# A change to a kernel

A Trainium2 kernel in raw Bass for eight cores. Each change is traced through the code before it is run; then its result is given, and at the end why.

## The inputs

From the reference program:

~~~python
kernel_name = 'mk_hybrid_d1_jaxref_r8_e373a1'
~~~

The reference program's inputs, by name, type and shape, before any split over the cores:

~~~text
L0_attn_a_x: float32 [2, 1024, 128]
L0_attn_a_W_q: float32 [128, 1024]
L0_attn_a_W_k: float32 [128, 1024]
L0_attn_a_W_v: float32 [128, 1024]
L0_attn_a_content_bias: float32 [16, 64]
L0_attn_a_relative_bias: float32 [16, 64]
L0_attn_a_W_rel: float32 [64, 64]
L0_attn_a_b_rel: float32 [64]
L0_attn_a_W_o: float32 [1024, 128]
L0_attn_a_b_o: float32 [128]
L0_attn_b_w_qkv: float32 [128, 384]
L0_attn_b_b_qkv: float32 [384]
L0_attn_b_w_out: float32 [128, 128]
L0_attn_b_b_out: float32 [128]
L0_ffn_W_r: float32 [128, 128]
L0_ffn_W_k: float32 [128, 128]
L0_ffn_W_v: float32 [128, 128]
L0_ffn_mu_r: float32 [128]
L0_ffn_mu_k: float32 [128]
~~~

## The kernel

This version passes the check below. Parts that the changes do not touch are left out, as marked.

~~~python
from contextlib import ExitStack
import numpy as np
import concourse.bass as bass
from concourse import mybir
P = 128
E = 128
NB, NT = 2, 1024
CORES = 8
QUARTERS = CORES // NB
OWN = NT // QUARTERS
NQ = OWN + 1
BLK = NT // P
H, D = 16, 64
NP_ = H // 2
CH = 512
CB = CH // P
NC = NT // CH
HALO = 16
SUB = 32
WIN = SUB + 2 * HALO
# ... lines 21 to 26 stand in the diff
PARTS = 3
KROWS = PARTS * PARTS * DB
EPS = 1e-5
INF = 10000.0
# ... lines 31 to 41 stand in the diff
ALU = mybir.AluOpType
ACT = mybir.ActivationFunctionType
# ... lines 44 to 52 stand in the diff
def columns(fields):
    at, found = 0, {}
# ... lines 55 to 58 left out
def constants():
    inv = (1.0 / np.float32(10000.0) ** (np.arange(0, D, 2, dtype=np.float32) / np.float32(D))).astype(np.float32)
    angle = (np.arange(HALO, -HALO - 1, -1, dtype=np.float32)[:, None] * inv[None, :]).astype(np.float32).astype(np.float64)
    enc = np.concatenate([np.sin(angle), np.cos(angle)], -1).T
# ... lines 63 to 65 left out
    mask = np.where(ok, 0.0, -INF / SCALE).reshape(BLK, P, WIN).transpose(1, 0, 2)
    return {"enc": enc, "mask": mask, "ident": np.eye(P)}
def rotations():
    theta = (1.0 / np.float32(1250.0) ** (np.arange(0, DB // 2, dtype=np.float32) / np.float32(DB // 2))).astype(np.float32)
    angle = (np.arange(NT, dtype=np.float32)[:, None] * theta[None, :]).astype(np.float32).astype(np.float64)
    return np.repeat(np.cos(angle), 2, axis=1), np.stack([-np.sin(angle), np.sin(angle)], -1).reshape(NT, DB)
def layouts(i):
# ... lines 73 to 79 stand in the diff
    w_out = a["L0_attn_b_w_out"].reshape(NP_, 2, 1, DB, E)
# ... lines 81 to 91 stand in the diff
        "wqkv": a["L0_attn_b_w_qkv"], "wq_swap": a["L0_attn_b_w_qkv"][:, swap],
        "bkv": wide(bqkv[E:]), "bq": np.stack([bqkv[:E], bqkv[swap]], 1),
        "rot_cos": rows(cos), "rot_sin": rows(sin), "wout": w_out,
# ... lines 95 to 101 stand in the diff
        first = quarter * OWN
        at = np.maximum(np.arange(first - 1, first + OWN), 0)
# ... lines 104 to 111 left out
def need(eng, semaphore, n):
    if n > 0:
        eng.wait_ge(semaphore, n)
def program(nc, ins, out_dram, xn_dram, rel_dram, key_dram, rotated_dram):
    ctx = ExitStack()
    with ctx:
        def sb(name, shape, dt=F32):
            return ctx.enter_context(nc.sbuf_tensor(name, shape, dt))
        def sem(name):
            return ctx.enter_context(nc.semaphore(name))
        def sems(text):
            return [sem(name) for name in text.split()]
        ps = ctx.enter_context(nc.psum_tensor("ps", [P, 8, 512], F32))
        x_tok = sb("x_tok", [P, BLK, E])
        ident = sb("ident", [P, P])
        mask = sb("mask", [P, BLK, WIN])
        band_at, band_w = columns(BAND)
        rest_at, rest_w = columns(REST)
        fold_at, fold_w = columns(FOLD)
        value_at, value_w = columns(VALUE)
        band = sb("band", [P, band_w])
        rest_in = sb("rest_in", [P, rest_w])
        wq, wk, cb_pair = (band[:, band_at[n]] for n in ("wq", "wk", "cb_pair"))
# ... lines 135 to 138 left out
        eps, one = sb("eps", [P, 1]), sb("one", [P, 1])
        ones = sb("ones", [D, P])
# ... lines 141 to 143 left out
        stat = sb("stat", [P, BLK, 6])
        mv = sb("mv", [P, BLK, 2])
        lnv = sb("lnv", [P, BLK])
        rstd = sb("rstd", [P, BLK])
        mx = sb("mx", [P, 2, CB * 2])
        tot = sb("tot", [P, 2, CB * 2])
# ... lines 150 to 156 stand in the diff
        kt = sb("kt", [P, 2, 2, CK])
        sm = sb("sm", [P, 2, CB, 2, WIN])
        pr = sb("pr", [P, 2, CB, 2, WIN])
        pt = sb("pt", [P, NP_, CH])
# ... lines 161 to 176 stand in the diff
        idle_late = mask[:].rearrange("p k w -> p (k w)")[:, 0:CH // 2].bitcast(BF16)
        kbuf = sb("kbuf", [P, 3 * CH + PARTS * CH // 2])
        kf, kneg, krest = (kbuf[:, k * CH:(k + 1) * CH].rearrange("p (k e) -> p k e", e=E) for k in range(3))
        kparts = kbuf[:, 3 * CH:].bitcast(BF16).rearrange("p (s t) -> p s t", s=PARTS)
        g_rel = kbuf[:, 0:RELW]
# ... lines 182 to 192 stand in the diff
            "p (s h k a d) -> p s h k a d", s=2, h=2, k=BLK, a=DB)
        r_buf = arena[:].rearrange("p (s h k t) -> p s h k t", s=2, h=2, k=BLK)
# ... lines 195 to 204 left out
        sel = wvo[:].rearrange("p h e -> p (h e)")[:, 0:HB * PARTS * KROWS // 2].bitcast(BF16).rearrange(
            "p (h s r) -> p h s r", h=HB, s=PARTS)
        o_t = fbuf[:, 7 * CH:7 * CH + QSEL * E]
# ... lines 208 to 215 stand in the diff
        guard_stored, xn_stored = sems("guard_stored xn_stored")
# ... lines 217 to 225 stand in the diff
         pv_ps, ze_ev, zo_ev, y_ps, x1_done) = sems(
            "q_ps q_ev k_ps k_ev s_ps s_added mx_done sub_done exp_done sum_done rec_done norm_done pt_ps pt_ev "
            "pv_ps ze_ev zo_ev y_ps x1_done")
        (f_st, f_mv, f_ln, f_rstd, f_xh, f_tps, f_tev, f_prevd, f_mixd, f_kps, f_rps, f_relu, f_sq, f_abs, f_exp, f_l1, f_ls, f_sig,
         f_vps, f_gate, f_out) = sems(
# ... lines 231 to 244 left out
        CLEARED = 10
# ... lines 246 to 250 left out
        STEPS = [(k, 0) for k in range(CB)] + [(k, 1) for k in range(CB)]
        NS = len(STEPS)
        def step_view(v, par):
            k, half = STEPS[v]
# ... lines 255 to 257 left out
        NA, ND = len(A_UNITS), len(D_UNITS)
# ... lines 259 to 298 stand in the diff
                    sp.wait_ge(signal, u + 1)
                    dst = key_parts(u, part, [[n * P, HB], [HB * n * P, DB], [1, n * P]])
                    sp.dma_start(dst, kparts[:, part, 0:n * P]).then_inc(key_stored[u], 16)
# ... lines 302 to 304 left out
            def load_keys(u):
                first, n, _, tokens = unit_rows(u)
                sp.wait_ge(key_stored[u], 16 * PARTS)
                for a in range(PARTS):
                    src = key_parts(u, 0, [[HB * n * P, PARTS * DB], [n * P, HB], [1, n * P]])
# ... lines 310 to 320 left out
            for pair in range(NP_):
                src = rotated_dram[pair * 2 * DB:(pair + 1) * 2 * DB, :].unsqueeze(1).broadcast_to([2 * DB, DB, NQ])
                sp.dma_start(rqx[:, pair, :], src).then_inc(rot_in, 16)
            sp.wait_ge(f_out, LAST)
            sp.dma_start(out_dram, out_sb).then_inc(out_stored, 16)
            sp.wait_ge(out_stored, 16)
        @block.gpsimd
        def _(pool):
            g = nc.gpsimd
            for view in (relkey, xT[:, 0:HALO], xT[:, HALO + NT:], zeros[:], fx[:, 0:1], x3[:, 0:1]):
                g.memset(view, 0.0).then_inc(cleared, 1)
            for view in (ones[:], one[:]):
                g.memset(view, 1.0).then_inc(cleared, 1)
            def prepare_weights():
                g.wait_ge(rest_loaded, 16)
                g.tensor_scalar(mu_rest[:], R["mu"], -1.0, 1.0, ALU.mult, ALU.add).then_inc(weights_ready, 1)
                g.wait_ge(weights_ready, 1)
                for k, w in enumerate((R["wr_t"], R["wk_t"])):
                    g.tensor_scalar(mixed_w[:, k, 0, :], w, R["mu"][:, k:k + 1], None, ALU.mult)
                    ins_ = g.tensor_scalar(mixed_w[:, k, 1, :], w, mu_rest[:, k:k + 1], None, ALU.mult)
# ... lines 341 to 349 stand in the diff
                g.wait_ge(mx_done, n + 1)
                g.tensor_tensor(v, v, mx[:, n % 2].unsqueeze(2).broadcast_to([P, CB * 2, WIN]), ALU.subtract).then_inc(sub_done, 1)
            def norm(n):
                v = pr[:, n % 2].rearrange("p k h w -> p (k h) w")
                g.wait_ge(rec_done, n + 1)
                g.tensor_tensor(v, v, rtot[:, n % 2].unsqueeze(2).broadcast_to([P, CB * 2, WIN]), ALU.mult).then_inc(norm_done, 1)
            def rotation(u):
# ... lines 357 to 359 left out
                src = kf[:, at].rearrange("p k (h d) -> p k h d", d=DB)
# ... lines 361 to 377 left out
            def turn_queries():
# ... lines 379 to 388 left out
                g.tensor_tensor(q_rot, q_rot, q_turn, ALU.add).then_inc(qp_rot, 1)
            def gather(pair):
                g.wait_ge(z_ev, pair + 1)
                if pair == 0:
                    g.wait_ge(rot_in, 16 * NP_)
# ... lines 394 to 412 stand in the diff
            g.wait_ge(y_ps, 4)
            g.wait_ge(ident_loaded, 16)
            g.memset(sel, 0.0).then_inc(sel_ready, 1)
            g.wait_ge(sel_ready, 1)
            for part in range(PARTS):
                rows = slice(part * PARTS * DB, (part + 1) * PARTS * DB)
                ins_ = g.tensor_scalar(sel[:, :, part, rows].rearrange("p h (b d) -> p h b d", d=DB),
# ... lines 420 to 437 left out
        def _(pe):
            t = nc.tensor
            def stay_warm(idle, n, bank):
# ... lines 441 to 478 stand in the diff
                need(t, q_ev, n)
                t.matmul(ps[:, 0, :], wq[:, p * P:(p + 1) * P], xT[:, HALO + c * CH:HALO + (c + 1) * CH], start=True, stop=True).then_inc(q_ps, 1)
                need(t, k_ev, n)
                for k in range(2):
                    mm = t.matmul(ps[:, 1 + k, 0:KH], wk[:, p * P:(p + 1) * P], xT[:, c * CH + k * KH:c * CH + (k + 1) * KH],
                                  start=True, stop=True)
                mm.then_inc(k_ps, 1)
            def scores(c, p):
                n = c * NP_ + p
# ... lines 488 to 498 stand in the diff
                t.wait_ge(norm_done, n + 1)
                need(t, pt_ev, n)
# ... lines 501 to 510 stand in the diff
                k, half = STEPS[v]
                need(t, ze_ev, n - 1)
                need(t, zo_ev, n - 1)
                for w in range(P // SUB):
                    win = k * (P // SUB) + w
                    for par in range(2):
                        rows = slice(par * WIN, (par + 1) * WIN)
# ... lines 518 to 587 left out
            def project_queries():
                t.wait_ge(x3_sel, QUARTERS)
                for k, w in enumerate((R["wqkv"][:, 0:E], R["wq_swap"])):
# ... lines 591 to 616 stand in the diff
                            t.wait_ge(rest_loaded, 16)
                        if c == 1 and p == NP_ - 1:
                            t.wait_ge(win_in[c], 32)
                            t.wait_ge(pt_ev, c * NP_ + NP_ // 2)
                            t.wait_ge(k_ev, NC * NP_)
                            weigh_values(c, 0)
                        turn_probs(c, p - 2)
                    if c == 1 and p in BEHIND:
# ... lines 625 to 639 stand in the diff
                    weigh_values(c, 0)
                    t.wait_ge(q_ev, NP_ + 2)
                    t.wait_ge(k_ev, NP_ + 2)
                else:
                    turn_mid(0)
                    t.wait_ge(s_added, NC * NP_)
# ... lines 646 to 833 left out
        def _(act):
            a = nc.scalar
            a.preload_act_table_set("natural_log_exp_and_others")
            a.wait_ge(fold_loaded, 16)
            a.wait_ge(relkey_ps, 1)
            a.wait_ge(cleared, CLEARED)
            for h in range(2):
                rows = slice(h * D, (h + 1) * D)
# ... lines 842 to 867 stand in the diff
                a.wait_ge(sub_done, n + 1)
                need(a, pt_ps, n - 1)
                a.activation(pr[:, p % 2], sm[:, p % 2], ACT.Exp, scale=SCALE).then_inc(exp_done, 1)
            def evac_probs(c, p):
                a.wait_ge(pt_ps, c * NP_ + p + 1)
# ... lines 873 to 879 stand in the diff
                a.copy(step_view(v, 0), ps[:, STEP_BANKS[c][v % 2], :].rearrange("p (w g t) -> p w g t", g=NP_ // 2, t=SUB)).then_inc(ze_ev, 1)
            def rstd_of(u, mv_s, ln_s, rstd_s):
# ... lines 882 to 884 left out
                a.activation(lnv[:, at], mv[:, at, 1], ACT.Ln, bias=eps[:, 0:1]).then_inc(ln_s, 1)
# ... lines 886 to 920 left out
            def split_high(u):
# ... lines 922 to 925 left out
                a.copy(kparts[:, 0, 0:n * P], ps[:, UNIT_BANKS[u][1], 0:n * P]).then_inc(b_hi, 1)
            def split_mid(u):
                first, n, at, _ = unit_rows(u)
# ... lines 929 to 951 stand in the diff
                        evac_even(c, 0)
# ... lines 953 to 1057 left out
            a.activation(ee, ee, ACT.Exp).then_inc(f_sig, 1)
        @block.vector
        def _(dve):
            d = nc.vector
            d.memset(idle_early, 0.0).then_inc(idle_zeroed, 1)
# ... lines 1063 to 1111 stand in the diff
            def total(c, p):
                n = c * NP_ + p
                d.wait_ge(exp_done, n + 1)
                d.tensor_reduce(tot[:, p % 2, :], pr[:, p % 2].rearrange("p k h w -> p (k h) w"), AX.X, ALU.add).then_inc(sum_done, 1)
# ... lines 1116 to 1118 left out
            def evac_odd(c, v):
                d.wait_ge(pv_ps, c * NS + v + 1)
                need(d, y_ps, 2 * c)
                d.tensor_copy(step_view(v, 1), ps[:, STEP_BANKS[c][v % 2] + 1, :].rearrange("p (w g t) -> p w g t", g=NP_ // 2, t=SUB)).then_inc(zo_ev, 1)
            X1_OF = [(0, 2), (2, 3), (3, 4)]
            def first_sum(u):
# ... lines 1125 to 1132 stand in the diff
                    d.tensor_tensor(x1[:, in_chunk], blocks(ps[:, Y_BANKS[half % 2], 0:2 * P]), x_tok[:, 2 * half:2 * half + 2, :],
                                    ALU.add).then_inc(x1_done, 1)
                d.wait_ge(x1_done, X1_OF[u][1])
                stats(u, lambda k: x1[:, at.start + k, :], f_st, f_mv)
            def stats(u, src, st_s, mv_s):
                first, n, _, _ = unit_rows(u)
                for k in range(n):
                    ins_ = d.bn_stats(stat[:, first + k, :], src(k))
                ins_.then_inc(st_s, 1)
                d.wait_ge(st_s, u + 1)
                for k in range(n):
                    ins_ = d.bn_aggr(mv[:, first + k, :], stat[:, first + k, :])
# ... lines 1145 to 1239 left out
            for c in range(NC):
                if c == 1:
                    first_sum(0)
                for p in range(NP_ + 1):
# ... lines 1244 to 1248 left out
                    if (c, p) == (1, NP_):
# ... lines 1250 to 1255 stand in the diff
                        if p == 1:
# ... lines 1257 to 1358 left out
            d.tensor_tensor(out_sb, s4[:, own], x4[:, 1:], ALU.add).then_inc(f_out, 1)
def kernel(**inputs):
# ... lines 1361 to 1363 left out
    maps = layouts(inputs)
# ... lines 1365 to 1371 stand in the diff
    r = run_bass_kernel_spmd(nc, maps, core_ids=list(range(CORES)))
    parts = [np.asarray(r.results[c]["out"]).transpose(1, 0, 2).reshape(OWN, E) for c in range(CORES)]
    return np.concatenate(parts, 0).reshape(NB, NT, E)
~~~

## The check

Each version is built for the chip and then run in the instruction-level simulator with its race detector on. The run must end, and the outputs must be finite and agree with the reference within bounds. A version can fail by a data race, a semaphore race, a deadlock, NaN or inf, wrong values, a read of memory that it has not written, or a refusal by the build. The simulator fills memory that was never written with NaN and refuses most reads of bytes that still belong to an earlier tile. The race detector takes semaphore waits and drains, with what follows from them, as order. Queue order serves between TensorE's matmuls and transposes, except in the row-tile case below; on another engine it does not order a compute instruction's write after an earlier compute instruction's read, whatever the distance. It also counts as data races, when nothing orders them, two engines on one PSUM bank and 32-partition quadrant, reads included; two matmuls from different row tiles of one tiling mode into one bank and quadrant; and two Pool instructions in which different Q7 cores both read or both write the same 16 partitions, the cores being counted from each operand's start partition. A wait on an engine's compute instruction covers its earlier compute instructions. Most reads of SBUF or PSUM bytes last written under another tensor's name are refused, padding included.

## Change 1, to the kernel above

~~~diff
--- before.py
+++ after.py
@@ -21,6 +21,9 @@
 NW = CH // SUB
 DELTAS = 2 * HALO + 1
 RELW = DELTAS * H
+HALVES = 2
+HH = H // HALVES
+HALFW = DELTAS * HH
 CK = CH + 2 * HALO
 KH = CK // 2
 HB, DB = 16, 8
@@ -31,11 +34,12 @@
 SCALE = 1.0 / float(np.sqrt(np.float32(H * D)))
 UNITS = [(0, 4), (4, 2), (6, 2)]
 UNIT_BANKS = [(3, 4), (0, 1), (2, 3)]
-R_BANKS = (2, 4, 6, 0, 3, 0, 5, 3)
-HEADS_FIRST = 4
+R_BANKS = ((2, 5, 0, 1), (6, 3, 4, 5))
+R_LATE = {4: 3, 5: 0, 6: 5, 7: 3}
+AHEAD = (4, 2)
 STEP_BANKS = ((5, 0), (0, 5))
 Y_BANKS = (4, 7)
-WARM_START = 12
+WARM_START = (5, 3, 2)
 WARM_TAIL = (6, 2, 12, 4, 3)
 WARM_END = (2, 14, 3, 3)
 QSEL = 3
@@ -44,9 +48,9 @@
 AX = mybir.AxisListType
 F32 = mybir.dt.float32
 BF16 = mybir.dt.bfloat16
-FOLD = [("wq_t", NP_ * E), ("w_rel", P), ("enc", DELTAS), ("rb_t", H), ("brel", 1)]
+FOLD = [("w_rel", P), ("enc", DELTAS), ("rb_t", H), ("brel", 1)]
 BAND = [("wq", H * D), ("wk", H * D), ("cb_pair", NP_)]
-VALUE = [("wv_t", H * E), ("wo", H * E)]
+VALUE = [("wv_t", NP_ * E), ("wo", NP_ * E)]
 REST = [("bo", E), ("bout", E), ("wr_t", E), ("wk_t", E), ("wv2_t", E), ("mu", 2), ("wqkv", 3 * E), ("wq_swap", E),
         ("bkv", 2 * E), ("bq", 2), ("rot_cos", BLK * DB), ("rot_sin", BLK * DB), ("wout", NP_ * E),
         ("cos_q", NQ), ("sin_q", NQ), ("mine", QUARTERS), ("has_prev", 1)]
@@ -73,7 +77,7 @@
     a = {k: np.asarray(v) for k, v in i.items()}
     const = {k: v.astype(np.float32) for k, v in constants().items()}
     cos, sin = (t.astype(np.float32) for t in rotations())
-    heads_t = lambda w: w.reshape(E, H, D).transpose(2, 1, 0).reshape(D, H * E)
+    pairs_t = lambda w: w.reshape(E, NP_, P).transpose(2, 1, 0).reshape(P, NP_ * E)
     rows = lambda t: t.reshape(BLK, P, DB).transpose(1, 0, 2).reshape(P, BLK * DB)
     wide = lambda v: np.broadcast_to(v, (P, v.shape[-1]))
     swap = np.arange(E).reshape(-1, 2)[:, ::-1].reshape(-1)
@@ -81,11 +85,10 @@
     w_out = np.broadcast_to(w_out, (NP_, 2, DB, DB, E)).reshape(NP_, P, E).transpose(1, 0, 2).reshape(P, NP_ * E)
     bqkv = a["L0_attn_b_b_qkv"]
     whole = {
-        "wq_t": a["L0_attn_a_W_q"].reshape(E, NP_, P).transpose(2, 1, 0).reshape(P, NP_ * E),
         "w_rel": np.tile(a["L0_attn_a_W_rel"], (2, 2)), "enc": np.tile(const["enc"], (2, 1)),
         "rb_t": np.tile(a["L0_attn_a_relative_bias"].T, (2, 1)), "brel": np.tile(a["L0_attn_a_b_rel"][:, None], (2, 1)),
         "wq": a["L0_attn_a_W_q"], "wk": a["L0_attn_a_W_k"], "cb_pair": a["L0_attn_a_content_bias"].reshape(NP_, P).T,
-        "wv_t": heads_t(a["L0_attn_a_W_v"]), "wo": a["L0_attn_a_W_o"].reshape(H, D, E).transpose(1, 0, 2).reshape(D, H * E),
+        "wv_t": pairs_t(a["L0_attn_a_W_v"]), "wo": a["L0_attn_a_W_o"].reshape(NP_, P, E).transpose(1, 0, 2).reshape(P, NP_ * E),
         "bo": wide(a["L0_attn_a_b_o"]), "bout": wide(a["L0_attn_b_b_out"]),
         "wr_t": a["L0_ffn_W_r"].T, "wk_t": a["L0_ffn_W_k"].T, "wv2_t": a["L0_ffn_W_v"].T,
         "mu": np.stack([a["L0_ffn_mu_r"], a["L0_ffn_mu_k"]], 1),
@@ -95,7 +98,7 @@
     }
     pack = lambda fields, of: np.concatenate([of[name] for name, _ in fields], 1)
     shared = {"fold": pack(FOLD, whole), "band": pack(BAND, whole), "value": pack(VALUE, whole),
-              "ident": const["ident"], "mask": const["mask"]}
+              "wq_t": pairs_t(a["L0_attn_a_W_q"]), "ident": const["ident"], "mask": const["mask"]}
     maps = []
     for core in range(CORES):
         b, quarter = divmod(core, QUARTERS)
@@ -150,7 +153,7 @@
         rtot = sb("rtot", [P, 2, CB * 2])
         wvo = sb("wvo", [P, H, E])
         xT = sb("xT", [P, NT + 2 * HALO])
-        rm = sb("rm", [P, BLK, WIN, H])
+        rm = sb("rm", [P, BLK, HALVES, WIN, HH])
         xw = sb("xw", [P, NC * NW * E + 2 * (NQ - OWN) * NP_])
         xwin = xw[:, 0:NC * NW * E].rearrange("p (c w e) -> p c w e", c=NC, w=NW)
         qt = sb("qt", [P, 2, CH])
@@ -161,16 +164,17 @@
         arena = sb("arena", [P, 2 * 2 * BLK * NQ])
         zh = arena[:, 0:H * CH].rearrange("p (h t) -> p h t", h=H)
         fold = arena[:, 0:fold_w]
-        value = arena[0:D, fold_w:fold_w + value_w]
-        xn = arena[:, fold_w + value_w:fold_w + value_w + BLK * E].rearrange("p (k e) -> p k e", e=E)
-        wq_t = fold[:, fold_at["wq_t"]].rearrange("p (g e) -> p g e", g=NP_)
-        wv_t = value[:, value_at["wv_t"]].rearrange("p (h e) -> p h e", h=H)
-        wo = value[:, value_at["wo"]].rearrange("p (h e) -> p h e", h=H)
+        value = arena[:, fold_w:fold_w + value_w]
+        xn_at = fold_w + value_w
+        xn = arena[:, xn_at:xn_at + BLK * E].rearrange("p (k e) -> p k e", e=E)
+        wq_t = arena[:, xn_at + BLK * E:xn_at + BLK * E + NP_ * E].rearrange("p (g e) -> p g e", g=NP_)
+        wv_t = value[:, value_at["wv_t"]].rearrange("p (g e) -> p g e", g=NP_)
+        wo = value[:, value_at["wo"]].rearrange("p (g e) -> p g e", g=NP_)
         fbuf = sb("fbuf", [P, 9 * CH])
         x1, xh, f_k, f_e, f_s = (fbuf[:, k * CH:(k + 1) * CH].rearrange("p (k e) -> p k e", e=E) for k in range(5))
         f_mix = fbuf[:, 5 * CH:7 * CH].rearrange("p (a t) -> p a t", a=2)
         f_prev = fbuf[:, 7 * CH:9 * CH].rearrange("p (a t) -> p a t", a=2)
-        rel_sb = fbuf[:, 0:BLK * RELW].rearrange("p (k a w) -> p k a w", k=BLK, a=2)
+        rel_sb = fbuf[:, 0:BLK * RELW].rearrange("p (k a w) -> p k a w", k=BLK, a=HALVES)
         fx = sb("fx", [P, NT + 1])
         x3 = sb("x3", [P, NT + 1])
         idle_early = x3[:, 1:1 + CH // 2].bitcast(BF16)
@@ -182,11 +186,12 @@
         c_rel = kbuf[:, RELW:2 * RELW]
         cd_rel = kbuf[0:D, 2 * RELW:3 * RELW]
         relkey = kbuf[:, 3 * RELW:3 * RELW + 2 * DELTAS]
-        k_turn = sb("k_turn", [P, 2, CH])
-        rk = sb("rk", [P, BLK, E])
-        v_tok = sb("v_tok", [P, BLK, E])
+        late = sb("late", [P, 2 * CH + 2 * BLK * E])
+        k_turn = late[:, 0:2 * CH].rearrange("p (a t) -> p a t", a=2)
+        rk = late[:, 2 * CH:2 * CH + BLK * E].rearrange("p (k e) -> p k e", e=E)
+        v_tok = late[:, 2 * CH + BLK * E:].rearrange("p (k e) -> p k e", e=E)
         xq = sb("xq", [P, QSEL, E])
-        ks = rm[:].rearrange("p k w h -> p (k w h)").bitcast(BF16).rearrange("p (h t) -> p h t", h=HB)
+        ks = rm[:].rearrange("p k a w h -> p (k a w h)").bitcast(BF16).rearrange("p (h t) -> p h t", h=HB)
         qs = xw[:, 0:HB * NQ // 2].bitcast(BF16).rearrange("p (h t) -> p h t", h=HB)
         rqx = xw[:, HB * NQ // 2:HB * NQ // 2 + NP_ * NQ].rearrange("p (g t) -> p g t", g=NP_)
         wf = pt[:].rearrange("p g t -> p (g t)")[:, 0:2 * 2 * BLK * DB * DB].rearrange(
@@ -208,8 +213,13 @@
         x4, xh4, k4, e4, s4 = (fbuf[:, k * CH:k * CH + QSEL * E].rearrange("p (k e) -> p k e", e=E) for k in range(5))
         fx4 = fbuf[:, 5 * CH:5 * CH + QSEL * E]
         out_sb = fbuf[:, 6 * CH:6 * CH + OWN].rearrange("p (k e) -> p k e", e=E)
-        x_loaded, ident_loaded, fold_loaded, band_loaded, mask_loaded, value_loaded, rest_loaded = sems(
-            "x_loaded ident_loaded fold_loaded band_loaded mask_loaded value_loaded rest_loaded")
+        kt_bufs = [kt[:, b] for b in range(2)] + [late[:, b * 2 * CK:(b + 1) * 2 * CK].rearrange("p (a t) -> p a t", a=2) for b in range(2)]
+        qt_bufs = [qt[:, b] for b in range(2)] + [late[:, 4 * CK:4 * CK + CH], fx[:, 1 + NT - CH:]]
+        x_loaded = [sem(f"x_loaded{half}") for half in range(2)]
+        wq_t_loaded = [sem(f"wq_t_loaded{half}") for half in range(2)]
+        ident_loaded, fold_loaded, band_loaded, mask_loaded, value_loaded, rest_loaded = sems(
+            "ident_loaded fold_loaded band_loaded mask_loaded value_loaded rest_loaded")
+        kt_cleared = sem("kt_cleared")
         cleared, weights_ready, residual_ready = sems("cleared weights_ready residual_ready")
         idle_zeroed = sem("idle_zeroed")
         st0, mv0, lnv0, rstd0, xn0, xt_ps, xt_ev = sems("st0 mv0 lnv0 rstd0 xn0 xt_ps xt_ev")
@@ -217,9 +227,11 @@
         win_in = [sem(f"win_in{c}") for c in range(NC)]
         relkey_ps, relkey_ev, cd_ready, g_ps, g_ev, c_ps, c_ev, r_ps, r_ev = sems(
             "relkey_ps relkey_ev cd_ready g_ps g_ev c_ps c_ev r_ps r_ev")
-        GROUPS = BLK // 2
-        rel_stored = [sem(f"rel_stored{g}") for g in range(GROUPS)]
-        rm_in = [sem(f"rm_in{g}") for g in range(GROUPS)]
+        REL_PARTS = [(0, 0, 2), (0, 2, 4), (1, 0, 4)]
+        rel_stored = [sem(f"rel_stored{g}") for g in range(len(REL_PARTS))]
+        rm_in = [sem(f"rm_in{g}") for g in range(len(REL_PARTS))]
+        rel_stored_late = sem("rel_stored_late")
+        rm_in_late = [sem(f"rm_in_late{half}") for half in range(HALVES)]
         rm_dve, rm_pool = sems("rm_dve rm_pool")
         wvo_ps, wvo_ev = sems("wvo_ps wvo_ev")
         (q_ps, q_ev, k_ps, k_ev, s_ps, s_added, mx_done, sub_done, exp_done, sum_done, rec_done, norm_done, pt_ps, pt_ev,
@@ -259,40 +271,57 @@
         block = ctx.enter_context(nc.Block())
         @block.sync
         def _(sp):
-            for dst, name, signal in ((x_tok[:], "x", x_loaded), (fold, "fold", fold_loaded), (ident[:], "ident", ident_loaded),
-                                      (band[:], "band", band_loaded), (mask[:], "mask", mask_loaded),
-                                      (value, "value", value_loaded)):
-                sp.dma_start(dst, ins[name]).then_inc(signal, 16)
+            half_x = lambda half: (x_tok[:, half * CB:(half + 1) * CB], ins["x"][:, half * CB:(half + 1) * CB])
+            half_wq_t = lambda half: (wq_t[:, half * HH // 2:(half + 1) * HH // 2, :],
+                                      ins["wq_t"].rearrange("p (g e) -> p g e", e=E)[:, half * HH // 2:(half + 1) * HH // 2, :])
+            sp.dma_start(*half_x(0)).then_inc(x_loaded[0], 16)
+            sp.dma_start(fold, ins["fold"]).then_inc(fold_loaded, 16)
+            sp.dma_start(*half_wq_t(0)).then_inc(wq_t_loaded[0], 16)
+            sp.dma_start(ident[:], ins["ident"]).then_inc(ident_loaded, 16)
+            sp.dma_start(*half_x(1)).then_inc(x_loaded[1], 16)
+            sp.dma_start(*half_wq_t(1)).then_inc(wq_t_loaded[1], 16)
+            sp.dma_start(band[:], ins["band"]).then_inc(band_loaded, 16)
+            sp.dma_start(mask[:], ins["mask"]).then_inc(mask_loaded, 16)
+            def store_rel(g):
+                half, lo, hi = REL_PARTS[g]
+                sp.wait_ge(r_ev, half * CB + hi)
+                dst = rel_dram[half, lo * P:hi * P, :].rearrange("(k p) w -> p k w", p=P)
+                sp.dma_start(dst, rel_sb[:, lo:hi, half, :]).then_inc(rel_stored[g], 16)
+            def load_windows(half, lo, hi, signal):
+                for j in range(P // SUB):
+                    src = bass.AP(tensor=rel_dram.tensor, offset=(half * NT + lo * P + j * SUB) * HALFW,
+                                  ap=[[HALFW - HH, SUB], [P * HALFW, hi - lo], [1, WIN * HH]])
+                    sp.dma_start(rm[j * SUB:(j + 1) * SUB, lo:hi, half].rearrange("p k w h -> p k (w h)"), src).then_inc(signal, 16)
+            def load_rel(g):
+                sp.wait_ge(rel_stored[g], 16)
+                load_windows(*REL_PARTS[g], rm_in[g])
+            store_rel(0)
+            store_rel(1)
+            load_rel(0)
+            store_rel(2)
+            load_rel(1)
+            load_rel(2)
+            sp.dma_start(value, ins["value"]).then_inc(value_loaded, 16)
             sp.wait_ge(cleared, CLEARED)
             sp.dma_start(xn_dram[0:HALO, :], zeros[:]).then_inc(guard_stored, 16)
             sp.dma_start(xn_dram[HALO + NT:, :], zeros[:]).then_inc(guard_stored, 16)
             sp.wait_ge(xn0, 2)
             sp.dma_start(xn_dram[HALO:HALO + NT, :].rearrange("(k p) e -> p k e", p=P), xn).then_inc(xn_stored, 16)
-            def store_rel(k):
-                sp.wait_ge(r_ev, k + 1)
-                sp.dma_start(rel_dram[k * P:(k + 1) * P, :], rel_sb[:, k].rearrange("p a w -> p (a w)")).then_inc(rel_stored[k // 2], 16)
-            def load_rel(g):
-                sp.wait_ge(rel_stored[g], 32)
-                for j in range(P // SUB):
-                    src = bass.AP(tensor=rel_dram.tensor, offset=(2 * g * P + j * SUB) * RELW,
-                                  ap=[[RELW - H, SUB], [P * RELW, 2], [1, WIN * H]])
-                    sp.dma_start(rm[j * SUB:(j + 1) * SUB, 2 * g:2 * g + 2].rearrange("p k w h -> p k (w h)"),
-                                 src).then_inc(rm_in[g], 16)
-            for k in range(CB):
-                store_rel(k)
-            load_rel(0)
-            load_rel(1)
             sp.dma_start(rest_in[:], ins["rest"]).then_inc(rest_loaded, 16)
-            sp.wait_ge(xn_stored, 16)
-            sp.wait_ge(guard_stored, 32)
-            for c in range(NC):
+            def load_tokens(c):
                 src = bass.AP(tensor=xn_dram.tensor, offset=c * CH * E, ap=[[E, WIN], [SUB * E, NW], [1, E]])
                 for par in range(2):
                     sp.dma_start(xwin[par * WIN:(par + 1) * WIN, c], src).then_inc(win_in[c], 16)
+            sp.wait_ge(xn_stored, 16)
+            sp.wait_ge(guard_stored, 32)
+            load_tokens(0)
             for k in range(CB, BLK):
-                store_rel(k)
-            load_rel(2)
-            load_rel(3)
+                sp.wait_ge(r_ev, HALVES * CB + k - CB + 1)
+                sp.dma_start(rel_dram[:, k * P:(k + 1) * P, :].rearrange("a p w -> p a w"), rel_sb[:, k]).then_inc(rel_stored_late, 16)
+            sp.wait_ge(rel_stored_late, 16 * CB)
+            for half in range(HALVES):
+                load_windows(half, CB, BLK, rm_in_late[half])
+            load_tokens(1)
             def store_keys(u):
                 first, n, _, _ = unit_rows(u)
                 for part, signal in enumerate((b_hi, b_mid, b_lo)):
@@ -341,9 +370,8 @@
                 ins_.then_inc(weights_ready, 1)
                 g.wait_ge(xn0, 2)
                 g.tensor_tensor(x_tok[:], x_tok[:], R["bo"].unsqueeze(1).broadcast_to([P, BLK, E]), ALU.add).then_inc(residual_ready, 1)
-            def add_mask(k, heads=slice(0, H)):
-                g.wait_ge(rm_in[k // 2], 64)
-                v = rm[:, k, :, heads]
+            def add_mask(k, half):
+                v = rm[:, k, half]
                 g.tensor_tensor(v, v, mask[:, k, :].unsqueeze(2).broadcast_to(list(v.shape)), ALU.add).then_inc(rm_pool, 1)
             def sub_max(n):
                 v = sm[:, n % 2].rearrange("p k h w -> p (k h) w")
@@ -394,19 +422,28 @@
                 need(g, o_ps, pair - 1)
                 g.tensor_tensor(g_sb[:, pair % 2, :], z_sb[:, pair % 2, :], rqx[:, pair, :], ALU.mult).then_inc(g_done, 1)
             g.wait_ge(mask_loaded, 16)
-            for k in range(2, CB):
-                add_mask(k, slice(HEADS_FIRST, H))
+            g.wait_ge(rm_in[0], 64)
+            add_mask(1, 0)
+            g.wait_ge(rm_in[1], 64)
+            add_mask(3, 0)
             for c in range(NC):
                 for p in range(NP_ + 1):
                     if p < NP_:
                         sub_max(c * NP_ + p)
+                    if (c, p) == (0, 2):
+                        g.wait_ge(rm_in[2], 64)
+                        add_mask(1, 1)
+                    if (c, p) == (0, 3):
+                        add_mask(3, 1)
                     if p >= 1:
                         norm(c * NP_ + p - 1)
                 if c == 0:
                     prepare_weights()
-                    for k in range(CB, BLK):
-                        add_mask(k)
-                    g.wait_ge(rm_pool, CB - 2 + CB)
+                    for half in range(HALVES):
+                        g.wait_ge(rm_in_late[half], 64)
+                        for k in range(CB, BLK):
+                            add_mask(k, half)
+                    g.wait_ge(rm_pool, CB + HALVES * CB)
                     g.wait_ge(rm_dve, CB)
                     g.memset(idle_late, 0.0).then_inc(idle_zeroed, 1)
             rotation(0)
@@ -441,38 +478,49 @@
                 for _ in range(n):
                     t.matmul(ps[:, bank, :], idle[:, 0:P], idle, start=True, stop=True)
             t.wait_ge(idle_zeroed, 1)
-            stay_warm(idle_early, WARM_START, 7)
+            stay_warm(idle_early, WARM_START[0], 7)
             t.wait_ge(fold_loaded, 16)
             t.matmul(ps[:, 2, 0:DELTAS], fold[0:D, fold_at["w_rel"]], fold[0:D, fold_at["enc"]], start=True, stop=True).then_inc(relkey_ps, 1)
-            t.wait_ge(relkey_ev, 1)
-            for g in range(NP_):
-                col = g % 4 * 2 * DELTAS
-                mm = t.matmul(ps[:, 3 + g // 4, col:col + 2 * DELTAS], wq_t[:, g, :], relkey, start=True, stop=True)
-            mm.then_inc(g_ps, 1)
+            stay_warm(idle_early, WARM_START[1], 7)
+            t.wait_ge(cleared, CLEARED)
+            t.wait_ge(cd_ready, 1)
+            for half in range(HALVES):
+                mm = t.matmul(ps[:, half, 0:HALFW], ones[:], cd_rel[:, half * HALFW:(half + 1) * HALFW], start=True, stop=True)
+            mm.then_inc(c_ps, 1)
+            def folded_keys(half):
+                t.wait_ge(wq_t_loaded[half], 16)
+                for g in range(HH // 2):
+                    col = g * 2 * DELTAS
+                    mm = t.matmul(ps[:, 3 + half, col:col + 2 * DELTAS], wq_t[:, half * HH // 2 + g, :], relkey, start=True, stop=True)
+                mm.then_inc(g_ps, 1)
             def turn_rows(half):
                 t.wait_ge(xn0, half + 1)
                 for k in range(CB):
                     mm = t.transpose(ps[:, 6 + half, k * P:(k + 1) * P], xn[:, half * CB + k, :], ident[:])
                 mm.then_inc(xt_ps, 1)
+            def relative_half(k, half, bank):
+                return t.matmul(ps[:, bank, 0:HALFW], xT[:, HALO + k * P:HALO + (k + 1) * P],
+                                g_rel[:, half * HALFW:(half + 1) * HALFW], start=True, stop=True)
+            def relative(k):
+                relative_half(k, 0, R_LATE[k])
+                relative_half(k, 1, R_LATE[k] + 1).then_inc(r_ps, 1)
+            t.wait_ge(relkey_ev, 1)
+            folded_keys(0)
             t.wait_ge(ident_loaded, 16)
             turn_rows(0)
-            t.wait_ge(cleared, CLEARED)
-            t.wait_ge(cd_ready, 1)
-            for k in range(2):
-                mm = t.matmul(ps[:, k, 0:RELW // 2], ones[:], cd_rel[:, k * RELW // 2:(k + 1) * RELW // 2], start=True, stop=True)
-            mm.then_inc(c_ps, 1)
-            def relative(k, bank):
-                for half in range(2):
-                    mm = t.matmul(ps[:, bank + half, 0:RELW // 2], xT[:, HALO + k * P:HALO + (k + 1) * P],
-                                  g_rel[:, half * RELW // 2:(half + 1) * RELW // 2], start=True, stop=True)
-                mm.then_inc(r_ps, 1)
+            folded_keys(1)
+            stay_warm(idle_early, WARM_START[2], 7)
+            t.wait_ge(g_ev, 1)
+            t.wait_ge(xt_ev, 1)
+            for k in range(CB):
+                if k == 2:
+                    t.wait_ge(c_ev, 1)
+                relative_half(k, 0, R_BANKS[0][k]).then_inc(r_ps, 1)
             t.wait_ge(g_ev, 2)
-            t.wait_ge(xt_ev, 1)
-            for k in range(CB - 1):
-                relative(k, R_BANKS[k])
-            t.wait_ge(c_ev, 1)
-            relative(CB - 1, R_BANKS[CB - 1])
-            t.wait_ge(r_ev, CB - 1)
+            for k in range(CB):
+                if k == CB - 1:
+                    t.wait_ge(r_ev, 2)
+                relative_half(k, 1, R_BANKS[1][k]).then_inc(r_ps, 1)
             turn_rows(1)
             def proj(c, p):
                 n = c * NP_ + p
@@ -488,11 +536,14 @@
                 t.wait_ge(q_ev, n + 1)
                 t.wait_ge(k_ev, n + 1)
                 need(t, s_added, n - 1)
+                if (c, p) == (0, 2):
+                    t.wait_ge(kt_cleared, 4)
+                buf = p % AHEAD[c]
                 for k in range(CB):
                     for j in range(P // SUB):
                         q0 = k * P + j * SUB
                         mm = t.matmul(ps[j * SUB:(j + 1) * SUB, 5 + p % 2, k * P:(k + 1) * P].rearrange("p (h w) -> p h w", h=2),
-                                      qt[:, p % 2, q0:q0 + SUB], kt[:, p % 2, :, q0:q0 + WIN], start=True, stop=True)
+                                      qt_bufs[buf][:, q0:q0 + SUB], kt_bufs[buf][:, :, q0:q0 + WIN], start=True, stop=True)
                 mm.then_inc(s_ps, 1)
             def turn_probs(c, p):
                 n = c * NP_ + p
@@ -501,10 +552,12 @@
                 for k in range(CB):
                     mm = t.transpose(ps[:, 7, k * P:(k + 1) * P], pr[:, p % 2, k].rearrange("p h w -> p (h w)"), ident[:])
                 mm.then_inc(pt_ps, 1)
-            def value_weights(k, bank):
-                for q4 in range(4):
-                    h = 4 * k + q4
-                    mm = t.matmul(ps[:, bank, q4 * P:(q4 + 1) * P], wv_t[:, h, :], wo[:, h, :], start=True, stop=True)
+            def value_weights(k):
+                for g in range(HH // 2):
+                    for par in range(2):
+                        rows = slice(par * D, (par + 1) * D)
+                        pair = k * HH // 2 + g
+                        mm = t.matmul(ps[:, 3 + par, g * P:(g + 1) * P], wv_t[rows, pair, :], wo[rows, pair, :], start=True, stop=True)
                 mm.then_inc(wvo_ps, 1)
             def weigh_values(c, v):
                 n = c * NS + v
@@ -591,26 +644,24 @@
                     t.matmul(ps[:, k, 0:NQ], w, x3q, start=True, stop=True).then_inc(qp_ps, 1)
             BEHIND = {1: turn_in, 2: gate_key, 3: value}
             t.wait_ge(band_loaded, 16)
-            t.wait_ge(value_loaded, 16)
-            t.wait_ge(r_ev, 2)
-            value_weights(0, 3)
             t.wait_ge(r_ev, CB)
             t.wait_ge(xt_ev, 2)
-            proj(0, 0)
-            value_weights(1, 4)
-            proj(0, 1)
+            for p in range(AHEAD[0]):
+                proj(0, p)
+            t.wait_ge(r_ev, HALVES * CB)
             for c in range(NC):
                 for p in range(NP_):
                     scores(c, p)
-                    if c == 0 and p == 0:
-                        for k in range(2, 4):
-                            need(t, wvo_ev, k - 1)
-                            value_weights(k, 3 + k % 2)
-                    if p + 2 < NP_:
-                        proj(c, p + 2)
+                    if c == 0 and p in (3, 4):
+                        t.wait_ge(value_loaded, 16)
+                        need(t, wvo_ev, 2 * (p - 3))
+                        value_weights(p - 3)
+                    if p + AHEAD[c] < NP_:
+                        proj(c, p + AHEAD[c])
                     if c == 0 and p == NP_ - 1:
-                        relative(CB, R_BANKS[CB])
-                        relative(CB + 1, R_BANKS[CB + 1])
+                        t.wait_ge(wvo_ev, 4)
+                        relative(CB)
+                        relative(CB + 1)
                     if p >= 2:
                         if c == 1 and p == 2:
                             t.wait_ge(x1_done, 2)
@@ -625,15 +676,15 @@
                         BEHIND[p](0)
                 if c == 0:
                     t.wait_ge(s_added, NP_)
-                    relative(CB + 2, R_BANKS[CB + 2])
-                    t.wait_ge(r_ev, CB + 1)
-                    relative(CB + 3, R_BANKS[CB + 3])
+                    relative(CB + 2)
+                    t.wait_ge(r_ev, HALVES * CB + 1)
+                    relative(CB + 3)
                     turn_probs(c, NP_ - 2)
-                    t.wait_ge(r_ev, CB + 2)
+                    t.wait_ge(r_ev, HALVES * CB + 2)
                     proj(1, 0)
                     turn_probs(c, NP_ - 1)
                     proj(1, 1)
-                    t.wait_ge(r_ev, BLK)
+                    t.wait_ge(r_ev, HALVES * CB + CB)
                 if c == 0:
                     t.wait_ge(win_in[c], 32)
                     t.wait_ge(pt_ev, NP_ // 2)
@@ -842,26 +893,35 @@
                 ins_ = a.activation(relkey[rows, h * DELTAS:(h + 1) * DELTAS], ps[rows, 2, 0:DELTAS], ACT.Identity,
                                     bias=fold[rows, fold_at["brel"]])
             ins_.then_inc(relkey_ev, 1)
-            a.wait_ge(mv0, 1)
-            a.activation(lnv[:], mv[:, :, 1], ACT.Ln, bias=eps[:, 0:1]).then_inc(lnv0, 1)
-            a.wait_ge(lnv0, 1)
-            a.activation(rstd[:], lnv[:], ACT.Exp, scale=-0.5).then_inc(rstd0, 1)
-            a.wait_ge(g_ps, 1)
-            for half in range(2):
-                a.copy(g_rel.rearrange("p (d h) -> p h d", h=H)[:, half * 8:half * 8 + 8, :],
-                       ps[:, 3 + half, 0:8 * DELTAS].rearrange("p (h d) -> p h d", d=DELTAS)).then_inc(g_ev, 1)
-            for half in range(2):
+            def rstd_first(half):
+                at = slice(half * CB, (half + 1) * CB)
+                a.wait_ge(mv0, half + 1)
+                a.activation(lnv[:, at], mv[:, at, 1], ACT.Ln, bias=eps[:, 0:1]).then_inc(lnv0, 1)
+                a.wait_ge(lnv0, half + 1)
+                a.activation(rstd[:, at], lnv[:, at], ACT.Exp, scale=-0.5).then_inc(rstd0, 1)
+            def keep_folded(half):
+                a.wait_ge(g_ps, half + 1)
+                a.copy(g_rel.rearrange("p (a d h) -> p a d h", a=HALVES, h=HH)[:, half],
+                       ps[:, 3 + half, 0:HALFW].rearrange("p (h d) -> p d h", d=DELTAS)).then_inc(g_ev, 1)
+            def turned_rows(half):
                 a.wait_ge(xt_ps, half + 1)
                 a.copy(xT[:, HALO + half * CH:HALO + (half + 1) * CH], ps[:, 6 + half, :]).then_inc(xt_ev, 1)
+            rstd_first(0)
+            keep_folded(0)
+            turned_rows(0)
+            keep_folded(1)
+            rstd_first(1)
+            turned_rows(1)
             def evac_proj(c, p):
                 n = c * NP_ + p
                 a.wait_ge(q_ps, n + 1)
-                need(a, s_ps, n - 1)
-                a.activation(qt[:, p % 2, :], ps[:, 0, :], ACT.Identity, bias=cb_pair[:, p:p + 1]).then_inc(q_ev, 1)
+                need(a, s_ps, p - AHEAD[0] + 1 if c == 0 else n - 1 if p >= 2 else AHEAD[0] + p + 1)
+                buf = p % AHEAD[c]
+                a.activation(qt_bufs[buf], ps[:, 0, :], ACT.Identity, bias=cb_pair[:, p:p + 1]).then_inc(q_ev, 1)
                 a.wait_ge(k_ps, n + 1)
                 for par in range(2):
                     rows = slice(D * par, D * par + D)
-                    ins_ = a.copy(kt[rows, p % 2, par, :].rearrange("p (a t) -> p a t", a=2), ps[rows, 1:3, 0:KH])
+                    ins_ = a.copy(kt_bufs[buf][rows, par, :].rearrange("p (a t) -> p a t", a=2), ps[rows, 1:3, 0:KH])
                 ins_.then_inc(k_ev, 1)
             def exp_s(c, p):
                 n = c * NP_ + p
@@ -873,7 +933,8 @@
                 a.copy(pt[:, p, :], ps[:, 7, :]).then_inc(pt_ev, 1)
             def evac_value_weights(k):
                 a.wait_ge(wvo_ps, k + 1)
-                a.copy(wvo[:, 4 * k:4 * k + 4, :], ps[:, 3 + k % 2, :].rearrange("p (h e) -> p h e", h=4)).then_inc(wvo_ev, 1)
+                for par in range(2):
+                    a.copy(wvo[:, HH * k + par:HH * (k + 1):2, :], ps[:, 3 + par, :].rearrange("p (h e) -> p h e", e=E)).then_inc(wvo_ev, 1)
             def evac_even(c, v):
                 a.wait_ge(pv_ps, c * NS + v + 1)
                 need(a, y_ps, 2 * c)
@@ -929,23 +990,20 @@
                 a.wait_ge(b_r1, u + 1)
                 a.copy(kparts[:, 1, 0:n * P], flat(krest[:, at])).then_inc(b_mid, 1)
             a.wait_ge(band_loaded, 16)
-            evac_value_weights(0)
-            evac_proj(0, 0)
-            evac_value_weights(1)
-            evac_proj(0, 1)
+            for p in range(AHEAD[0]):
+                evac_proj(0, p)
             for c in range(NC):
                 if c == 1:
                     rstd_of(0, f_mv, f_ln, f_rstd)
                 for p in range(NP_ + 1):
-                    if c == 0 and p == 0:
-                        for k in range(2, 4):
-                            evac_value_weights(k)
                     if p >= 1:
                         exp_s(c, p - 1)
+                    if c == 0 and p in (3, 4):
+                        evac_value_weights(p - 3)
                     if (c, p) == (1, 4):
                         sigmoid(0)
-                    if p + 2 < NP_:
-                        evac_proj(c, p + 2)
+                    if p + AHEAD[c] < NP_:
+                        evac_proj(c, p + AHEAD[c])
                     if p >= 2:
                         evac_probs(c, p - 2)
                     if (c, p) == (1, NP_ - 1):
@@ -1063,49 +1121,71 @@
             d.memset(eps[:], EPS)
             d.memset(kt[D:P, :, 0, :], 0.0).then_inc(cleared, 1)
             d.memset(kt[0:D, :, 1, :], 0.0).then_inc(cleared, 1)
-            d.wait_ge(x_loaded, 16)
-            for k in range(BLK):
-                ins_ = d.bn_stats(stat[:, k, :], x_tok[:, k, :])
-            ins_.then_inc(st0, 1)
-            d.wait_ge(st0, 1)
-            for k in range(BLK):
-                ins_ = d.bn_aggr(mv[:, k, :], stat[:, k, :])
-            ins_.then_inc(mv0, 1)
+            def stats_first(half):
+                at = range(half * CB, (half + 1) * CB)
+                d.wait_ge(x_loaded[half], 16)
+                for k in at:
+                    ins_ = d.bn_stats(stat[:, k, :], x_tok[:, k, :])
+                ins_.then_inc(st0, 1)
+                d.wait_ge(st0, half + 1)
+                for k in at:
+                    ins_ = d.bn_aggr(mv[:, k, :], stat[:, k, :])
+                ins_.then_inc(mv0, 1)
+            def normalise_first(half):
+                d.wait_ge(rstd0, half + 1)
+                for k in range(half * CB, (half + 1) * CB):
+                    ins_ = d.tensor_scalar(xn[:, k, :], x_tok[:, k, :], mv[:, k, 0:1], rstd[:, k:k + 1], ALU.subtract, ALU.mult)
+                ins_.then_inc(xn0, 1)
+            def evac_relative_half(k, half):
+                d.wait_ge(r_ps, half * CB + k + 1)
+                d.tensor_tensor(rel_sb[:, k, half], ps[:, R_BANKS[half][k], 0:HALFW], c_rel[:, half * HALFW:(half + 1) * HALFW],
+                                ALU.add).then_inc(r_ev, 1)
+            def evac_relative(k):
+                bank = R_LATE[k]
+                d.wait_ge(r_ps, HALVES * CB + k - CB + 1)
+                d.tensor_tensor(rel_sb[:, k], ps[:, bank:bank + 2, 0:HALFW], c_rel.rearrange("p (a w) -> p a w", a=HALVES),
+                                ALU.add).then_inc(r_ev, 1)
+            def add_mask(k, half):
+                v = rm[:, k, half]
+                d.tensor_tensor(v, v, mask[:, k, :].unsqueeze(2).broadcast_to(list(v.shape)), ALU.add).then_inc(rm_dve, 1)
+            stats_first(0)
             d.wait_ge(fold_loaded, 16)
             d.wait_ge(relkey_ev, 1)
-            d.tensor_tensor(cd_rel.rearrange("p (d h) -> p d h", h=H), relkey[0:D, 0:DELTAS].unsqueeze(2).broadcast_to([D, DELTAS, H]),
-                            fold[0:D, fold_at["rb_t"]].unsqueeze(1).broadcast_to([D, DELTAS, H]), ALU.mult).then_inc(cd_ready, 1)
-            d.wait_ge(rstd0, 1)
-            for k in range(BLK):
-                ins_ = d.tensor_scalar(xn[:, k, :], x_tok[:, k, :], mv[:, k, 0:1], rstd[:, k:k + 1], ALU.subtract, ALU.mult)
-                if k % CB == CB - 1:
-                    ins_.then_inc(xn0, 1)
+            shape = [D, HALVES, DELTAS, HH]
+            d.tensor_tensor(cd_rel.rearrange("p (a d h) -> p a d h", a=HALVES, h=HH),
+                            relkey[0:D, 0:DELTAS].unsqueeze(1).unsqueeze(3).broadcast_to(shape),
+                            fold[0:D, fold_at["rb_t"]].rearrange("p (a h) -> p a h", a=HALVES).unsqueeze(2).broadcast_to(shape),
+                            ALU.mult).then_inc(cd_ready, 1)
+            normalise_first(0)
             d.wait_ge(c_ps, 1)
-            d.tensor_copy(c_rel.rearrange("p (a w) -> p a w", a=2), ps[:, 0:2, 0:RELW // 2]).then_inc(c_ev, 1)
+            d.tensor_copy(c_rel.rearrange("p (a w) -> p a w", a=HALVES), ps[:, 0:2, 0:HALFW]).then_inc(c_ev, 1)
+            stats_first(1)
             d.wait_ge(c_ev, 1)
-            def evac_relative(k):
-                bank = R_BANKS[k]
-                d.wait_ge(r_ps, k + 1)
-                d.tensor_tensor(rel_sb[:, k], ps[:, bank:bank + 2, 0:RELW // 2], c_rel.rearrange("p (a w) -> p a w", a=2),
-                                ALU.add).then_inc(r_ev, 1)
             for k in range(CB):
-                evac_relative(k)
+                evac_relative_half(k, 0)
+            normalise_first(1)
+            for k in range(CB):
+                evac_relative_half(k, 1)
+            for b in range(2, 4):
+                d.memset(kt_bufs[b][D:P, 0, :], 0.0).then_inc(kt_cleared, 1)
+                d.memset(kt_bufs[b][0:D, 1, :], 0.0).then_inc(kt_cleared, 1)
             d.wait_ge(mask_loaded, 16)
-            for k in range(CB):
-                v = rm[:, k, :, 0:H if k < 2 else HEADS_FIRST]
-                d.wait_ge(rm_in[k // 2], 64)
-                d.tensor_tensor(v, v, mask[:, k, :].unsqueeze(2).broadcast_to(list(v.shape)), ALU.add).then_inc(rm_dve, 1)
-            d.wait_ge(rm_dve, CB)
+            d.wait_ge(rm_in[0], 64)
+            add_mask(0, 0)
+            d.wait_ge(rm_in[1], 64)
+            add_mask(2, 0)
             def add_relative(c, p):
                 n = c * NP_ + p
                 d.wait_ge(s_ps, n + 1)
                 need(d, exp_done, n - 1)
-                if (c, p) == (0, HEADS_FIRST // 2):
-                    d.wait_ge(rm_pool, CB - 2)
-                if (c, p) == (1, 0):
-                    d.wait_ge(rm_pool, CB - 2 + CB)
+                if c == 0 and p % (NP_ // 2) == 0:
+                    half = p // (NP_ // 2)
+                    d.wait_ge(rm_dve, 2 * (half + 1))
+                    d.wait_ge(rm_pool, 2 * (half + 1))
+                if c == 1 and p % (NP_ // 2) == 0:
+                    d.wait_ge(rm_pool, CB + CB * (p // (NP_ // 2) + 1))
                 d.tensor_tensor(sm[:, p % 2], ps[:, 5 + p % 2, :].rearrange("p (k h w) -> p k h w", h=2, w=WIN),
-                                rm[:, c * CB:(c + 1) * CB, :, 2 * p:2 * p + 2].rearrange("p k w h -> p k h w"),
+                                rm[:, c * CB:(c + 1) * CB, 2 * p // HH, :, 2 * p % HH:2 * p % HH + 2].rearrange("p k w h -> p k h w"),
                                 ALU.add).then_inc(s_added, 1)
                 d.wait_ge(s_added, n + 1)
                 d.tensor_reduce(mx[:, p % 2, :], sm[:, p % 2].rearrange("p k h w -> p (k h) w"), AX.X, ALU.max).then_inc(mx_done, 1)
@@ -1125,8 +1205,9 @@
                 first, n, at, _ = unit_rows(u)
                 if u == 0:
                     d.wait_ge(residual_ready, 1)
-                    for g in range(GROUPS):
-                        d.wait_ge(rel_stored[g], 32)
+                    for g in range(len(REL_PARTS)):
+                        d.wait_ge(rel_stored[g], 16)
+                    d.wait_ge(rel_stored_late, 16 * CB)
                 for half in range(*X1_OF[u]):
                     d.wait_ge(y_ps, half + 1)
                     in_chunk = slice(half * 2 % CB, half * 2 % CB + 2)
@@ -1250,6 +1331,11 @@
                         evac_odd(c, 0)
                     if p >= 1:
                         total(c, p - 1)
+                    if (c, p) == (0, 2):
+                        d.wait_ge(rm_in[2], 64)
+                        add_mask(0, 1)
+                    if (c, p) == (0, 3):
+                        add_mask(2, 1)
                     if c == 1:
                         if p == 0:
                             norm_first(0)
@@ -1365,7 +1451,7 @@
     ins = {k[3:]: nc.dram_tensor(k, v.shape, mybir.dt.from_np(v.dtype), kind="ExternalInput").ap() for k, v in maps[0].items()}
     out = nc.dram_tensor("out", [P, OWN // P, E], F32, kind="ExternalOutput").ap()
     xn = nc.dram_tensor("normalised", [NT + 2 * HALO, E], F32, kind="Internal").ap()
-    rel = nc.dram_tensor("relative", [NT, RELW], F32, kind="Internal").ap()
+    rel = nc.dram_tensor("relative", [HALVES, NT, HALFW], F32, kind="Internal").ap()
     key = nc.dram_tensor("key_parts", [PARTS * P * NT], BF16, kind="Internal").ap()
     rotated = nc.dram_tensor("rotated", [P, NQ], F32, kind="Internal").ap()
     program(nc, ins, out, xn, rel, key, rotated)
~~~

### Trace

1. Hunks in order.
- Constants: HALVES=2, HH=8, HALFW=33*8=264; new R_BANKS, R_LATE, AHEAD=(4,2), WARM_START.
- Fields and layouts: `wq_t` leaves `fold`; `wv_t` and `wo` become pair layouts of 128 rows.
- Buffers: `rm` [P,8,2,64,8]; `value` takes 128 partitions; `wq_t` follows `xn` in `arena`; `late` replaces `k_turn`, `rk`, `v_tok`; `kt_bufs` and `qt_bufs` have four entries.
- Semaphores: `x_loaded` and `wq_t_loaded` in halves, `kt_cleared`, `rel_stored` and `rm_in` per REL_PARTS, late ones.
- SP: new load order, stores by half, late stores and windows.
- Pool: masks by (block, half).
- PE: prologue by halves, four projections ahead, value weights at p=3,4.
- ACT and DVE: matching evacuations and memsets. `rel_dram` is [2,1024,264].

2. Space and ranges. `late` holds 1024+2048=3072 floats, the same as its three predecessors. Key buffers 2 and 3 take 4*544=2176, and query buffer 2 ends at 2688. Query buffer 3 is `fx[:, 513:1025]`, 512 wide, clear of the memset of `fx[:, 0:1]`. In `arena`, fold_w=128+33+16+1=178, value ends at 2226, xn at 3250, wq_t at 4274, below 8224. No growth.

3. Are the folded keys laid out alike on both sides? Pair g writes columns g*66 + h*33 + d of bank 3+half, 264 in all. `keep_folded` reads "(h d)" with d=33 into "(a d h)". The constant term `cd_rel` is also "(a d h)", with 3 free dims per operand, which fits tensor_tensor's 3-D patterns. Its sum uses 64 partitions of `ones` and 264 columns. Equal layouts.

4. Window loads. The address for row r, window w is r*256 + w*8 + h = r*264 + (w-r)*8 + h, so delta is w-r. The last row ends at 31*256+512=8448=32*264, the end of the same 32 rows. No load therefore needs a row of a later part. REL_PARTS waits `r_ev` 2, 4, 8; each store gives 16 and each load 4*16=64, matching the waits. Late: `r_ev` 9..12, stores total 64 = 16*CB, windows 64 per half.

5. Prologue banks. The first half uses 2, 5, 0, 1. Bank 2 was read by ACT, closed by `relkey_ev`. Banks 0 and 1 are read by the c_rel copy, closed by `t.wait_ge(c_ev, 1)` at k==2. The second half uses 6, 3, 4, 5: bank 6 closes by `xt_ev` 1, banks 3 and 4 by `g_ev` 2, bank 5 by `r_ev` 2, which is half 0's block 1. `turn_rows(1)` uses bank 7, after only PE's own warm matmuls. Projections in 0..2 wait for `r_ev` 4, which covers 2,5,0,1; scores in 5,6 wait for `r_ev` 8.

6. Can the prologue lock? PE waits `cd_ready`; DVE gives it after `stats_first(0)` and `relkey_ev`, neither needing further PE work. ACT: rstd(0), keep(0), turned(0), keep(1), rstd(1). rstd(1) needs `mv0` 2, which DVE gives after `c_ps`, already issued. DVE's half-0 evacuations need `r_ps` 4, which needs `g_ev` 1, `xt_ev` 1, `c_ev` 1. `normalise_first(1)` needs `rstd0` 2, and ACT reaches it after `g_ps` 2, issued before the relative matmuls. PE's k==3 second-half wait on `r_ev` 2 is met by earlier DVE work. No cycle.

7. Four-deep buffers. evac_proj(0,4) reuses buffer 0 after `s_ps` 1; (0,7) reuses buffer 3 after `s_ps` 4. For c=1, p=0 waits 5 (scores (0,4)), p=1 waits 6 (scores (0,5)), and p=2 waits n-1=9, scores (1,0). All are exact last readers. The zero halves of buffers 2 and 3 are memset in the complementary partitions to ACT's copies, so they do not overlap, and `t.wait_ge(kt_cleared, 4)` closes the first read at (0,2). Buffers 0 and 1 keep their old zeros, covered by `cleared`.

8. Aliasing in time. Later writers of k_turn, rk, v_tok and fx are partly left out; the printed rotation sits behind the c loop, and the feed-forward path starts from `x1_done`, behind `y_ps`, which PE issues after scores (0,7). Same tensor names avoid a foreign-name read. `arena` is overwritten by `zh` only after `pv_ps`; PE has by then read value and waited `win_in`, which follows xn's store.

9. Value weights. Input row par*64+d of pair g is head 2g+par. Even and odd rows are two row tiles, and they write banks 3 and 4 respectively, never one bank. The evacuation `wvo[:, HH * k + par:HH * (k + 1):2, :]` selects 8k+par, +2, +4, +6: four heads for 512 columns. It increments twice per k; k=1 waits for 2 and relative(4) for 4. ACT evacuates k=0 at p=3 after exp(2), and PE issues it after scores (0,3), whose `s_added` 2 comes earlier. The value load sits behind `load_rel(2)`, which needs only `r_ev` 8. No cycle.

10. Late banks. relative(4) takes 3,4 after `wvo_ev` 4; relative(5) takes 0,1 after the last projection was evacuated (`q_ev`, `k_ev` 8 in scores (0,7)); relative(6) takes 5,6 after `s_added` 8; relative(7) takes 3,4 after `r_ev` 9. proj(1,0) waits 10, and the next scores wait 12. `evac_relative(k)` waits `r_ps` 9..12, correct after eight single increments. Its unchanged call sites are left out.

11. Masks. DVE adds (0,0),(2,0),(0,1),(2,1); Pool (1,0),(3,0),(1,1),(3,1). p=0 waits 2 and 2, p=4 waits 4 and 4. Could (0,4) lock? Pool's add at (0,3) precedes norm(2) and needs only mx 4. c=1 waits 8 at p=0 and 12 at p=4, matching Pool's half-outer order. Pool's idle memset waits 12 and 4, so every mask reader has finished. The SP late loads need DVE's evacuations and, of Pool, only work issued before its wait for them, so Pool's wait for them ends.

12. Could the half-wise store collide with DVE writing the other half of `rel_sb`? The store reads [lo:hi, 0] while DVE writes [k, 1]: disjoint 264-float runs. The fbuf reuse waits 16 on each of three stores and 64 on the late ones.

13. No fault is found. The riskiest new access is the read of key buffers 2 and 3 inside `late`; `t.wait_ge(kt_cleared, 4)` together with `k_ev` closes it. What remains is in left-out lines: call sites and late writers. The forecast is that the version passes.

Verdict before the run: it passes the check (chance of passing: 88 in 100).

### Result

The version passed the check. It also gave the right result on a Trainium2 chip.

## Why change 1 passed

A near version failed with a data race:

~~~text
RaceCondition: Serialization hazard (Pool instruction with Q7 core 4 writing SBUF partitions 64-79 then Pool instruction with Q7 core 0 writing SBUF partitions 64-79): the earlier instruction is Pool instruction #12 and engine Pool is only synchronized with Pool instructions through #4 when the current instruction issues; two Q7 cores both reading, or both writing, the same 16 SBUF partitions at the same time can corrupt data and hang the Pool engine (seen on trn2 hardware). Make the Pool engine wait for the earlier instruction's completion before it issues the current one.
Earlier instruction:
[cut]
~~~

From that version to this one:

~~~diff
--- before.py
+++ after.py
@@ -361,7 +361,4 @@
             for view in (ones[:], one[:]):
                 g.memset(view, 1.0).then_inc(cleared, 1)
-            for b in range(2, 4):
-                g.memset(kt_bufs[b][D:P, 0, :], 0.0).then_inc(kt_cleared, 1)
-                g.memset(kt_bufs[b][0:D, 1, :], 0.0).then_inc(kt_cleared, 1)
             def prepare_weights():
                 g.wait_ge(rest_loaded, 16)
@@ -1170,4 +1167,7 @@
             for k in range(CB):
                 evac_relative_half(k, 1)
+            for b in range(2, 4):
+                d.memset(kt_bufs[b][D:P, 0, :], 0.0).then_inc(kt_cleared, 1)
+                d.memset(kt_bufs[b][0:D, 1, :], 0.0).then_inc(kt_cleared, 1)
             d.wait_ge(mask_loaded, 16)
             d.wait_ge(rm_in[0], 64)
~~~

The easiest place to break was the zeroing of the two new key buffers in `late`, which `scores(0, 2)` first needs. In this version the vector engine does it: `d.memset(kt_bufs[b][D:P, 0, :], 0.0)` and `d.memset(kt_bufs[b][0:D, 1, :], 0.0)`. `t.wait_ge(kt_cleared, 4)` then holds the matmuls. ACT copies only into the complementary halves.

The near version issued the same four memsets from Pool. The deciding rule comes from the check's description and the message: Q7 cores are counted from the operand's start partition. A memset from `D` = 64 therefore uses core 0 for partitions 64-79, while a start-0, 128-partition memset uses core 4 for them. Nothing made Pool wait for the earlier one; the message says Pool was synchronised only through #4 when the later instruction issued, and the earlier is #12. The earlier text is cut, so the pair is only likely: a full-height memset such as `g.memset(view, 1.0)` on `one[:]`, against the first `[D:P, 0, :]` memset.

Moving the four memsets to `d` removes Pool's start-64 writes. Pool's remaining printed memsets appear to start at partition 0, so each 16-partition group keeps its core. This version also gave the right result on a chip.

The trace in hindsight. The forecast was right. Step 7 decided it, by matching the memset halves, the ACT copies and `t.wait_ge(kt_cleared, 4)`. Step 7 did not mention which engine runs the memsets or how Q7 cores are counted, which is what the near version shows to matter. Step 8 rested on left-out later writers of `k_turn`, `rk`, `v_tok` and `fx`, and step 10 on left-out call sites of `evac_relative`; the pass settles both for the check.

To carry over. When clears are added for a buffer split at partition 64, check which engine issues them: on Pool, a start-64 write after a start-0 full-height write puts two Q7 cores on the same partitions unless a completion wait or an explicit drain stands between them.
